# A change to a kernel

A Trainium2 kernel in raw Bass. Each change is traced through the code before it is run; then its result is given, and at the end why.

## The inputs

From the reference program:

~~~python
kernel_name = 'mk_audio_tower_d4_tok_audfeat512_r4_7ce488'
~~~

The reference program's inputs, by name, type and shape:

~~~text
x: float32 [4, 750, 128]
L0_tok_weight: float32 [128, 384]
L0_tok_bias: float32 [128]
L0_attn_expand: float32 [128, 544]
L0_attn_project: float32 [256, 128]
L0_attn_position_bias_mult: float32 []
L0_ffn_gfc1_w: float32 [128, 128]
L0_ffn_gfc1_b: float32 [128]
L0_ffn_gfc2_w: float32 [8, 128]
L0_ffn_gfc2_b: float32 [8]
L0_ffn_W1: float32 [512, 128]
L0_ffn_b1: float32 [512]
L0_ffn_W2: float32 [128, 512]
L0_ffn_b2: float32 [128]
L0_ffn_ln_g: float32 [128]
L0_ffn_ln_b: float32 [128]
L0_ffn_tv_W1: float32 [8, 512, 128]
L0_ffn_tv_b1: float32 [8, 512]
L0_ffn_tv_W2: float32 [8, 128, 512]
L0_ffn_tv_b2: float32 [8, 128]
L0_ffn_tv_ln_g: float32 [8, 128]
L0_ffn_tv_ln_b: float32 [8, 128]
L1_attn_Wq: float32 [128, 128]
L1_attn_bq: float32 [128]
L1_attn_Wk: float32 [128, 128]
L1_attn_bk: float32 [128]
L1_attn_Wv: float32 [128, 128]
L1_attn_bv: float32 [128]
L1_attn_Wo: float32 [128, 128]
L1_attn_bo: float32 [128]
L1_ffn_gate_Wk: float32 [128, 128]
L1_ffn_gate_bk: float32 [128]
L1_ffn_expert_queries: float32 [8, 128]
L1_ffn_Wqkv: float32 [8, 384, 128]
L1_ffn_bqkv: float32 [8, 384]
L1_ffn_Wo: float32 [8, 128, 128]
L1_ffn_bo: float32 [8, 128]
L1_ffn_g1: float32 [8, 128]
L1_ffn_be1: float32 [8, 128]
L1_ffn_W1: float32 [8, 512, 128]
L1_ffn_bf1: float32 [8, 512]
L1_ffn_W2: float32 [8, 128, 512]
L1_ffn_bf2: float32 [8, 128]
L1_ffn_g2: float32 [8, 128]
L1_ffn_be2: float32 [8, 128]
L2_attn_Wq: float32 [128, 128]
L2_attn_Wk: float32 [128, 128]
L2_attn_Wv: float32 [128, 128]
L2_attn_W1: float32 [16, 256]
L2_attn_b1: float32 [16]
L2_attn_W2: float32 [1, 16]
L2_attn_b2: float32 [1]
L2_ffn_attn_w: float32 [128, 1]
L2_ffn_attn_b: float32 [1]
L2_ffn_gate_w: float32 [128, 8]
L2_ffn_gate_b: float32 [8]
L2_ffn_w1: float32 [8, 128, 512]
L2_ffn_b1: float32 [8, 512]
L2_ffn_w2: float32 [8, 512, 128]
L2_ffn_b2: float32 [8, 128]
L3_attn_Wq: float32 [1024, 128]
L3_attn_Wk: float32 [1024, 128]
L3_attn_Wv: float32 [1024, 128]
L3_attn_Wo: float32 [128, 1024]
L3_ffn_gate_w: float32 [128, 8]
L3_ffn_gate_b: float32 [8]
L3_ffn_w1: float32 [8, 128, 256]
L3_ffn_b1: float32 [8, 256]
L3_ffn_w2: float32 [8, 256, 128]
L3_ffn_b2: float32 [8, 128]
~~~

## The kernel

This version passes the check below. Parts that the changes do not touch are left out, as marked.

~~~python
from contextlib import ExitStack, contextmanager
from dataclasses import dataclass
import concourse.bass as bass
from concourse import mybir
F32 = mybir.dt.float32
BF16 = mybir.dt.bfloat16
ALU = mybir.AluOpType
ACT = mybir.ActivationFunctionType
X = mybir.AxisListType.X
XY = mybir.AxisListType.XY
B, T_IN, D = 4, 750, 128
CONTEXT = 3
T = T_IN - CONTEXT + 1
P = 128
NT = (T + P - 1) // P
# ... lines 16 to 88 left out
        self.engine, self.per_turn, self.n, self.loops = engine, per_turn, {}, []
# ... lines 90 to 96 left out
    def take(self, name, count=1):
        self.n[name] = self.n.get(name, 0) + count
        return self.now(name)
    @contextmanager
    def loop(self, eng, name, turns, entered):
        before = dict(self.n)
# ... lines 103 to 188 left out
    now, before, after, keys = e < RUN, e > 0, e + 1 < RUN, e + 2 < RUN
# ... lines 190 to 265 left out
def last_attention_entries():
    out = [("query", 0, None), ("value", 0, None)]
    for e in range(E):
        for u in (5, 3, 4, 0):
            out.append(("score", e, u))
        if e + 1 < E:
            out.append(("query", e + 1, None))
        out.append(("score", e, 1))
        if e + 1 < E:
            out.append(("value", e + 1, None))
        out.append(("score", e, 2))
    return out
LAST = last_attention_entries()
LAST_AT = {entry: i for i, entry in enumerate(LAST)}
LAST_UNIT = {i: n for n, i in enumerate(i for i, entry in enumerate(LAST) if entry[0] == "score")}
SPREAD_LAG, WEIGH_LAG = 3, 4
def slot_of(entry):
    return Y_SLOT if entry[0] == "score" and causal_keys(entry[2]) <= 512 else X_SLOT
def last_entry(i):
    return LAST[i] if 0 <= i < len(LAST) else (None, None, None)
def slot_before(i):
    return max((j for j in range(i) if slot_of(LAST[j]) == slot_of(LAST[i])), default=None)
def last_attention_cost(i):
    tiles = [last_entry(i - lag)[2] for lag in (0, SPREAD_LAG, WEIGH_LAG)]
    fill, spread, weigh = (0 if u is None else u + 1 for u in tiles)
    more = {"query": 1.4, "value": 1.2}.get(last_entry(i)[0], 0.2)
# ... lines 292 to 369 left out
def audio_tower(nc, A, per_turn):
    with ExitStack() as ctx:
        def sb(name, shape, dt=F32):
            return ctx.enter_context(nc.sbuf_tensor(name, shape, dt))
        S = {name: ctx.enter_context(nc.semaphore(name)) for name in SEMAPHORES}
        ps = ctx.enter_context(nc.psum_tensor("ps", [P, 8, 512], F32))
# ... lines 376 to 489 left out
        def flat(ap):
            return ap[:, :, :].rearrange("p t d -> p (t d)")
# ... lines 492 to 526 left out
        tanh_buffers = (hid[:, 0, :], hid[:, 1, :], hid[:, 2, :], hid[:, 3, :], masked[:, 0, :], masked[:, 1, :],
                        flat(att), attT[:, :], KT[:, 0, :], KT[:, 1, :], xT[:, 0:TP], merged[:, 0:TP])
        outs2, sum2 = (masked[:, 0, :], masked[:, 1, :]), KT[:, 0, :]
        def planes4(lane, e, f):
            return (flat(lane.V[0]), flat(lane.V[1]), lane.probs[0], lane.probs[1])[2 * (e % 2) + f]
# ... lines 532 to 536 left out
        HEADS_BANK, SPREAD_BANK = 3, 4
# ... lines 538 to 540 left out
        def last_probs(lane, i):
            return (*lane.probs, more_probs)[LAST_UNIT[i] % 3]
        def last_probsT(lane, i):
            return (lane.probsT, more_probsT)[LAST_UNIT[i] % 2]
# ... lines 545 to 552 left out
        def _(sp):
# ... lines 554 to 556 left out
            sp.dma_start(flat(hid)[:, 0:2 * E * P], A["merge_rows"].broadcast_to([P, 2 * E * P]))\
# ... lines 558 to 576 left out
            def spill(first):
                for b in range(first, first + LANES):
                    sp.wait_ge(S["h_ready"], n.take("h_ready"))
                    sp.dma_start(saved["h"][b, :, :], flat(lanes[b % LANES].h)).then_inc(S["h_spilled"], 16)
                    if b + LANES < B:
                        load_x(b + LANES)
                for b in range(first, first + LANES):
                    sp.wait_ge(S["front_done"], n.take("front_done"))
                    sp.dma_start(saved["xn"][b, :, :], flat(lanes[b % LANES].xn)).then_inc(S["front_spilled"], 16)
# ... lines 586 to 589 left out
            def spill_merged(b):
                sp.wait_ge(S["merged"], n.take("merged"))
                sp.dma_start(saved["h"][b, :, :], flat(h)).then_inc(S["merged_spilled"], 16)
                sp.wait_ge(S["merged_spilled"], n.take("merged_spilled", 16))
            def load_hn(b):
                sp.dma_start(flat(tails[b % 2].hn), saved["h"][b, :, :]).then_inc(S[f"hn_loaded_{b % 2}"], 16)
# ... lines 596 to 603 left out
            def experts():
                for e in range(-1, RUN + 1):
# ... lines 606 to 609 left out
                    for what, *at in expert_steps(e):
                        n.take("ring_done", ENTRIES.get(what, 0))
                        if what == "values" and at[1] == 1:
# ... lines 613 to 620 left out
                            if first_of_stage(e - 1):
                                spill_merged(batch_of(e - 2))
                                sp.dma_start(flat(h), saved["h"][batch_of(e - 1), :, :]).then_inc(S["h_loaded"], 16)
# ... lines 624 to 630 left out
                        elif what == "merge" and at[1] == 0 and e < RUN:
                            sp.wait_ge(S["wr_free"], n.take("wr_free"))
                            load_wr(e)
                            if first_of_stage(e):
                                sp.wait_ge(S["base_ready"], n.now("base_ready"))
                                sp.dma_start(flat(xn), saved["xn"][batch_of(e), :, :]).then_inc(S["base_loaded"], 16)
# ... lines 637 to 750 left out
        def _(pe):
# ... lines 752 to 1081 left out
            def tail():
# ... lines 1083 to 1130 left out
                def spread_half(lane, k, half):
# ... lines 1132 to 1134 left out
                    mm.then_inc(S[f"spread0_{k}"], 1)
# ... lines 1136 to 1140 left out
                def taken(k):
                    pe.wait_ge(S[f"taken0_{k}"], n.take(f"taken0_{k}"))
# ... lines 1143 to 1215 left out
                def last(lane, k, i):
# ... lines 1217 to 1223 left out
                    at = i - SPREAD_LAG
                    turned_tiles = last_entry(at)[2] + 1 if last_entry(at)[0] == "score" else 0
                    def spread(half):
                        for j in range(3 * half, min(3 * half + 3, turned_tiles)):
                            mm = pe.transpose(ps[:, SPREAD_BANK, (j % 3) * P:(j % 3 + 1) * P],
                                              last_probs(lane, at)[:, j * P:(j + 1) * P], ident)
                        mm.then_inc(S[f"spread{half}_{k}"], 1)
                    what, e, u = last_entry(i - WEIGH_LAG)
                    if what == "score" and u < 3:
                        taken(k)
                    elif what == "score":
# ... lines 1235 to 1238 left out
                    if what == "score":
                        tiles = u + 1
                        if LAST_UNIT[i - WEIGH_LAG]:
                            pe.wait_ge(S[f"heads_done_{k}"], n.take(f"heads_done_{k}"))
                        slot_done(LAST_AT["value", e, None])
                        for j in range(tiles):
                            mm = pe.matmul(ps[:, HEADS_BANK, 0:D], last_probsT(lane, i - WEIGH_LAG)[:, j, :],
# ... lines 1246 to 1250 left out
                    what, e, u = entry = last_entry(i)
# ... lines 1252 to 1262 left out
                    elif what == "score":
# ... lines 1264 to 1362 left out
        def _(act):
            n = Tally("scalar", per_turn)
            def turned(dst):
                act.wait_ge(S["turned1"], n.take("turned1"))
                act.activation(dst[:, H0:T], ps[:, 5, 0:T - H0], ACT.Copy).then_inc(S["copied1"], 1)
            def turned_x(lane):
                for half, (lo, hi) in enumerate(HALVES):
                    act.wait_ge(S["xn_turned"], n.take("xn_turned"))
                    act.activation(lane.xT_[:, lo:hi], ps[:, 4 + half, 0:hi - lo], ACT.Copy)\
# ... lines 1372 to 1386 left out
            def values(dst, tiles=NT):
                for t in range(tiles):
                    act.wait_ge(S["tok_ready"], n.take("tok_ready"))
                    act.activation(dst[:, t, :], ps[:, 4 + t % 4, 0:D], ACT.Copy).then_inc(S["tok_done_a"], 1)
            def attention(spec):
# ... lines 1392 to 1399 left out
                def copy_half(u):
                    tiles = len(key_tiles(spec.keys(u)))
                    if tiles > 3:
                        act.wait_ge(S["turned1"], n.take("turned1"))
                        act.activation(flat(probsT[:, 3:tiles, :]), ps[:, 5, 0:(tiles - 3) * P], ACT.Copy)\
# ... lines 1405 to 1414 left out
            def fuse(heads):
                for i, (what, e) in enumerate(fuse_steps(heads)):
                    act.wait_ge(S["fuse_ready"], n.take("fuse_ready"))
                    dst = natural[:, e % 2, :] if what == "turned" else fused[:, e, :]
                    act.activation(dst, ps[:, i % 4, 0:dst.shape[1]], ACT.Copy).then_inc(S["fuse_done"], 1)
            def experts():
# ... lines 1421 to 1435 left out
                def shift():
# ... lines 1437 to 1440 left out
                    for lo, hi in HALVES:
                        src = entry()
                        act.activation(shift_rows[0:SHIFT * GROUP, lo:hi], src[0:SHIFT * GROUP, 0:hi - lo], ACT.Copy)\
                            .then_inc(S["ring_done"], 1)
                def lifts(half):
                    lo, hi = HALVES[half]
                    act.wait_ge(S["group_ready"], n.take("group_ready"))
                    act.activation(lift[:, lo:hi], ps[:, 6, 0:hi - lo], ACT.Copy).then_inc(S["lifted"], 1)
# ... lines 1449 to 1459 left out
                def values(x, half):
                    src = entry()
                    act.activation(V32[x % 2][:, 3 * half:3 * half + 3, :, 0:HD],
                                   src[:, 0:H0].rearrange("p (t h d) -> p t h d", t=3, h=E), ACT.Copy)\
# ... lines 1464 to 1482 left out
                        elif what == "turn_att":
                            halves(attT, ACT.Identity, bias=bv[:, 0:1])
                        elif what == "turn_x1":
                            halves(attT, ACT.Identity, scale=wr[:, WR_NORM:WR_NORM + 1],
                                   bias=wr[:, WR_NORM + 1:WR_NORM + 2])
                        elif what == "up":
                            gelu(hid[:, at[1] % FT, :], at[1] // FT, WR_BIAS + at[1] % FT)
                        elif what == "down":
                            gelu(down_out, at[1], WR_BIAS + FT)
                        elif what == "load_exp" and e < RUN:
                            load_exp()
                n.take("stacks_loaded", 2 * len(Q_PARTS) * 16)
            act.wait_ge(S["consts_loaded"], 48)
            act.activation(C("rel"), C("rel"), ACT.Sigmoid, bias=R("mult")).then_inc(S["decay_ready"], 1)
            def front(lane):
                act.wait_ge(S["lane_free"], n.take("lane_free"))
                for t in range(NT):
                    act.wait_ge(S["tok_ready"], n.take("tok_ready"))
                    act.activation(lane.h[:, t, :], ps[:, 4 + t % 4, 0:D], ACT.Relu).then_inc(S["tok_done_a"], 1)
                act.sem_inc(S["x_free"], 1)
                yield
                turned_x(lane)
                feat([(ACT.Copy, QT[0:QK0, 0, :], {}), (ACT.Copy, KT[0:QK0, 0, :], {}),
                      (ACT.Copy, hid[:, 0, :], {}), (ACT.Gelu, hid[:, 1, :], {})])
                for t in range(NT):
                    act.wait_ge(S["tok_ready"], n.take("tok_ready"))
                    act.activation(lane.y[:, t, :], ps[:, 4 + t % 4, P:2 * P], ACT.Gelu)
                    act.activation(V[:, t, :], ps[:, 4 + t % 4, 0:P], ACT.Copy).then_inc(S["tok_done_a"], 1)
                attention(LAYER0)
                turned(attT)
                n.take("tok_ready", NT)
                yield
                turned_x(lane)
                feat([(ACT.Relu, hid[:, 0, :], {"bias": C("gfc1_b"), "sums": True})], lane.half_sum)
                yield
                n.take("tok_ready")
                act.wait_ge(S["tok_ready"], n.take("tok_ready"))
                act.activation(lane.merged[:, 0:F], ps[:, 5 + lane.k, :], ACT.Copy).then_inc(S["first_merged"], 1)
                yield
                feat([(ACT.Relu, hid[:, f, :], {"bias": lane.merged_b1[:, f:f + 1]}) for f in range(FT)])
                n.take("tok_ready", NT)
                yield
                turned_x(lane)
                rb = C("rope_bias")
                feat([(ACT.Identity, hid[:, i, :], {"bias": rb[:, i:i + 1]}) for i in range(4)])
                values(V, NT + 1)
                attention(LAYER1)
                yield
                turned_x(lane)
                feat([(ACT.Identity, hid[:, 0, :], {"bias": C("gate_kb")})])
                n.take("tok_ready", NT)
                yield
            for b in range(0, B, LANES):
                in_turns(front(lanes[0]), front(lanes[1]))
            gate_exponentials(B * NT, ex_all, lg2_all)
            experts()
            def tail():
                used = {}
                def feat(k, dst, src, func, **more):
                    act.wait_ge(S[f"feat_ready_{k}"], n.take(f"feat_ready_{k}"))
                    act.activation(dst, src, func, **more).then_inc(S[f"feat_done_{k}"], 1)
                def turn(lane, k, bank):
                    act.wait_ge(S[f"turned1_{k}"], n.take(f"turned1_{k}"))
                    act.activation(lane.xT[:, H0:T], ps[:, bank + 1, 0:T - H0], ACT.Copy)\
                        .then_inc(S[f"copied1_{k}"], 1)
                def mixed(lane, k, part):
                    for i in range(4 * part, min(4 * part + 4, 6)):
                        lo, hi = HALVES[i % 2]
                        src = ps[:, 5 + i % 3, 0:hi - lo]
                        if i // 2 == 0:
                            feat(k, lane.probs[0][:, lo:hi], src, ACT.Identity, bias=C("b1_2"))
                        elif i // 2 == 1:
                            feat(k, lane.QT[1][:, lo:hi], src, ACT.Copy)
                        else:
                            feat(k, lane.QT[0][:, lo:hi], src, ACT.Copy, scale=float(D) ** -0.5)
                def exponentials(lane, k):
                    act.wait_ge(S[f"max_ready_{k}"], n.take(f"max_ready_{k}"))
                    act.activation(cut(lane.probs[0][:, 0:T], T), ps[:, 5:7, 0:T // 2], ACT.Exp, bias=lane.neg_top[:, 0:1],
                                   accum_out=lane.total[:, 0:1]).then_inc(S[f"probs_ready_{k}"], 1)
                def add(lane, k, u, q, more=False):
# ... lines 1563 to 1568 stand in the diff
                    quad, s = ADDITIVE[u][q] if u < NT else (), 4 * u + q
                    if quad and s >= TANH_SLOTS and not more:
                        act.wait_ge(S["hidden_used"], used[0] + s - TANH_SLOTS + 1)
                    first, end = (2, len(quad)) if more else (0, 2)
                    for i, (g, _) in list(enumerate(quad))[first:end]:
                        if q == 1 and u and i == 2:
                            exponentials(lane, k)
                        last = act.activation(tanh_buffers[4 * (s % TANH_SLOTS) + i][:, 0:T], lane.QT[1][:, 0:T], ACT.Tanh,
                                              bias=lane.hqb[:, u * (P // 8) + g:u * (P // 8) + g + 1])
                    if quad and more:
                        last.then_inc(S["hidden_ready"], 1)
                    elif q == 1 and not quad:
                        exponentials(lane, k)
                def pool(lane, k, i):
                    if i == 0:
                        for half, (lo, hi) in enumerate(HALVES):
                            feat(k, hid[:, 0, lo:hi], ps[:, 5 + half, 0:hi - lo], ACT.Copy)
                    elif i == 1:
                        act.wait_ge(S[f"logits_ready_{k}"], n.take(f"logits_ready_{k}"))
                        act.activation(hid[:, 1, 0:T], hid[:, 0, 0:T], ACT.Exp, bias=lane.pooled[:, 1:2],
                                       accum_out=lane.half_sum[:, 0:1]).then_inc(S[f"exps_ready_{k}"], 1)
                def gate(lane, k, tiles):
                    logits2, exps = lane.gating[1], lane.gating[2]
                    act.wait_ge(S[f"logits_ready_{k}"], n.take(f"logits_ready_{k}"))
                    act.activation(exps[:, 0:tiles, :], logits2[:, 0:tiles, :], ACT.Exp)\
                        .then_inc(S[f"exps_ready_{k}"], 1)
                def second(k, what, e, i):
                    first, bias = 2 * (FT + 1) * e, wts[:, e % 2, W2_BIAS:W2_END]
                    if what == "up2":
                        for at in (2 * i, 2 * i + 1):
                            half, f = divmod(at, FT)
                            lo, hi = HALVES[half]
                            feat(k, hid[:, f, lo:hi], ps[:, 4 + (first + at) % 4, 0:hi - lo], ACT.Gelu,
                                 bias=bias[:, f:f + 1])
                    else:
                        lo, hi = HALVES[i]
                        feat(k, outs2[e % 2][:, lo:hi], ps[:, 4 + (first + 2 * FT + i) % 4, 0:hi - lo], ACT.Gelu,
# ... lines 1606 to 1611 stand in the diff
                            .then_inc(S[f"taken1_{k}"], 1)
                    what, e, u = entry = last_entry(i)
                    if what is None:
                        return
                    n.take(f"slot_ready_{k}")
                    first = slot_banks(entry)[0]
                    if what == "score":
                        unit, keys = LAST_UNIT[i], causal_keys(u)
                        at = unit % 2
                        act.wait_ge(S[f"max_ready_{k}"], n.take(f"max_ready_{k}"))
                        act.activation(cut(last_probs(lane, i)[:, 0:keys], keys), slot_ap(entry, keys), ACT.Exp,
                                       bias=lane.neg_top[:, at:at + 1], scale=float(D) ** -0.5,
                                       accum_out=lane.total[:, unit % 4:unit % 4 + 1]).then_inc(S[f"slot_done_{k}"], 1)
                        return
                    act.wait_ge(S[f"slot_ready_{k}"], n.now(f"slot_ready_{k}"))
                    if what == "query":
                        for half, (lo, hi) in enumerate(HALVES):
                            copy = act.activation(lane.QT[e % 2][:, lo:hi], ps[:, first + half, 0:hi - lo], ACT.Copy)
                    else:
                        copy = act.activation(flat(lane.V[e % 2]).rearrange("p (a n) -> p a n", a=2),
                                              ps[:, first:first + 2, 0:H0], ACT.Copy)
                    copy.then_inc(S[f"slot_done_{k}"], 1)
                def fourth(lane, k, e, half):
                    lo, hi = HALVES[half]
                    tiles, bias = F3 // P, fourth_w[:, e, W4_BIAS:W4_END]
                    for f in range(tiles):
                        feat(k, planes4(lane, e, f)[:, lo:hi], ps[:, (4 * e + 2 * half + f) % 2, 0:hi - lo], ACT.Relu,
                             bias=bias[:, f:f + 1])
                load_exp()
                for b, part, (what, *at) in TAIL:
                    lane, k = tails[b % 2], b % 2
                    if what == "turn":
                        turn(lane, k, 0 if part == 3 else 5)
                    elif what == "mixed":
                        mixed(lane, k, *at)
                    elif what in ("add", "more"):
                        add(lane, k, *at, what == "more")
                    elif what == "pool":
                        pool(lane, k, *at)
                    elif what == "gate" and at[0] == 0:
                        gate(lane, k, 1 if part == 0 else NT)
                    elif what == "fuse":
                        fuse(at[0])
                    elif what in ("up2", "down2"):
                        second(k, what, *at)
                    elif what == "back2":
                        load_exp()
                    elif what == "last":
                        last(lane, k, *at)
                    elif what == "up4":
                        fourth(lane, k, *at)
                    elif what == "bias" and at[0] == 0:
                        feat(k, lane.QT[0][0:E, 0:4 * P], ps[0:E, 2, 0:4 * P], ACT.Copy)
                        feat(k, lane.QT[1][0:E, 0:3 * P], ps[0:E, 3, 0:3 * P], ACT.Copy)
            tail()
        @block.vector
        def _(v):
            n = Tally("vector", per_turn)
            def over(ap, tiles, width):
                return ap.unsqueeze(1).to_broadcast([P, tiles, width])
            def ready():
                v.drain().then_inc(S["operand_ready"], 1)
            def norm_parts(src, dst, measured=False, lane=lanes[0]):
                for t in range(0 if measured else NT):
                    v.bn_stats(lane.stats[:, t, :], src[:, t, :])
                    if t == 2:
                        yield
                v.drain()
                yield
                for t in range(NT):
                    v.bn_aggr(lane.mv[:, t, :], lane.stats[:, t, :])
                v.drain()
                v.tensor_scalar(lane.var, lane.mv[:, :, 1], EPS, None, ALU.add).then_inc(S["var_ready"], 1)
                yield
                v.wait_ge(S["rstd_ready"], n.take("rstd_ready"))
                for t in range(NT):
                    v.tensor_scalar(dst[:, t, :], src[:, t, :], lane.mv[:, t, 0:1], lane.rstd[:, t:t + 1],
                                    ALU.subtract, ALU.mult)
                    if t == 2:
                        yield
# ... lines 1692 to 1711 left out
            def attention(spec, dst):
# ... lines 1713 to 1725 left out
                def copy_half(u):
                    tiles = min(3, len(key_tiles(spec.keys(u))))
                    v.wait_ge(S["turned0"], n.take("turned0"))
                    v.tensor_copy(flat(probsT[:, 0:tiles, :]), ps[:, 4, 0:tiles * P]).then_inc(S["copied0"], 1)
# ... lines 1730 to 1787 left out
            def experts():
# ... lines 1789 to 1823 left out
                def add_product(base):
                    v.wait_ge(S[base], n.take(base))
                    src = entry()
                    halves = [flat(buf).rearrange("p (a n) -> p a n", a=2) for buf in (y, x1)]
# ... lines 1828 to 1879 left out
            for out, base, at in ((lng, R("ln_g"), 0), (lnb, R("ln_b"), E * P)):
                tasks = flat(hid)[:, at:at + E * P]
# ... lines 1882 to 1904 left out
            def front(lane, b):
# ... lines 1906 to 1917 left out
                v.tensor_tensor(flat(h), flat(h), flat(x1), ALU.add)
# ... lines 1919 to 1968 left out
                v.tensor_tensor(flat(h), flat(h), flat(y), ALU.add)
# ... lines 1970 to 2000 left out
            def tail():
# ... lines 2002 to 2024 left out
                def mixed(lane, k, part):
                    if part == 0:
                        pairs = flat(lane.probsT).rearrange("p (g j) -> p g j", j=8)
# ... lines 2028 to 2037 left out
                    for i in (6, 7):
                        v.wait_ge(S[f"tok_ready_{k}"], n.take(f"tok_ready_{k}"))
                        some = slice(3 * (i - 6), 3 * (i - 6) + 3)
                        v.tensor_copy(flat(lane.V[0][:, some, :]), ps[:, 5 + i % 3, 0:H0]).then_inc(S[f"tok_done_{k}"], 1)
                def weighed(b, lane, k, u):
                    if u == 0 and b != 1:
                        v.wait_ge(S[f"out_free_{k}"], n.take(f"out_free_{k}"))
                    v.wait_ge(S[f"heads_ready_{k}"], n.take(f"heads_ready_{k}"))
                    v.scalar_tensor_tensor(lane.h[:, u, :], ps[:, 7, 0:D], lane.rtotal[:, 0:1], lane.hn[:, u, :],
                                           ALU.mult, ALU.add).then_inc(S[f"heads_done_{k}"], 1)
                def peak(lane, k):
                    top, neg_top = lane.top[:, 0:1], lane.neg_top[:, 0:1]
                    v.wait_ge(S[f"scores_ready_{k}"], n.take(f"scores_ready_{k}"))
                    v.tensor_reduce(top, ps[:, 5:7, 0:T // 2], XY, ALU.max)
                    v.drain()
                    v.tensor_scalar(top, top, R("b2_2"), None, ALU.add)
                    v.drain()
                    v.tensor_tensor(neg_top, R("b2_2"), top, ALU.subtract).then_inc(S[f"max_ready_{k}"], 1)
                def take_half(lane, k, half):
                    v.wait_ge(S[f"spread0_{k}"], n.take(f"spread0_{k}"))
                    v.tensor_copy(flat(lane.probsT[:, 3 * half:3 * half + 3, :]), ps[:, 7, 0:H0])\
                        .then_inc(S[f"taken0_{k}"], 1)
                def add(b, lane, k, u, q):
                    if u == 0:
                        return
                    if q == 0:
                        if u > 1:
                            weighed(b, lane, k, u - 2)
                        peak(lane, k)
                    elif q == 2:
                        take_half(lane, k, 0)
                        v.reciprocal(lane.rtotal[:, 0:1], lane.total[:, 0:1])
                        v.drain()
                    elif q == 3:
                        take_half(lane, k, 1)
                        if u == NT:
                            weighed(b, lane, k, NT - 1)
                            v.drain().then_inc(S[f"hn_free_{k}"], 1)
                def pool(lane, k, i):
                    pooled = lane.pooled
                    if i == 0:
                        v.wait_ge(S[f"feat_done_{k}"], n.take(f"feat_done_{k}", 2))
                        v.tensor_reduce(pooled[:, 0:1], hid[:, 0, 0:T], X, ALU.max)
                        v.drain()
                        v.tensor_scalar(pooled[:, 0:1], pooled[:, 0:1], R("pool_b"), None, ALU.add)
                        v.drain()
                        v.tensor_tensor(pooled[:, 1:2], R("pool_b"), pooled[:, 0:1], ALU.subtract)\
                            .then_inc(S[f"logits_ready_{k}"], 1)
                    elif i == 1:
                        v.wait_ge(S[f"exps_ready_{k}"], n.take(f"exps_ready_{k}"))
                        v.tensor_tensor(hid[:, 2, 0:T], hid[:, 1, 0:T], lane.xT[:, 0:T], ALU.mult)
                        v.reciprocal(lane.rtotal[:, 0:1], lane.half_sum[:, 0:1])
                        v.drain()
                        v.tensor_reduce(pooled[:, 2:3], hid[:, 2, 0:T], X, ALU.add)
                        v.drain()
                        v.tensor_scalar(pooled[:, 3:4], pooled[:, 2:3], lane.rtotal[:, 0:1], None, ALU.mult)
                        v.drain()
                        v.tensor_scalar(lane.spread, ones, pooled[:, 3:4], None, ALU.mult)
                        ready(k)
                    else:
                        v.wait_ge(S[f"tok_ready_{k}"], n.take(f"tok_ready_{k}"))
                        v.tensor_tensor(lane.gating[0][:, 0, :], ps[:, 7, 0:8], R("gate_b2"), ALU.add)\
                            .then_inc(S[f"tok_done_{k}"], 1)
                        v.drain()
                def gate(lane, k, part, i):
                    if i == 0:
                        gating[k] = gating_parts(1 if part == 0 else NT, part == 0, *lane.gating, lane.gates, f"_{k}")
                    next(gating[k])
                def merge2(lane, k, e):
                    column(lane, e, 1)
                    v.wait_ge(S[f"feat_done_{k}"], n.take(f"feat_done_{k}", 2 * (FT + 1)))
                    if e == 0:
                        v.tensor_scalar(sum2[:, 0:T], outs2[0][:, 0:T], lane.gcol[:, 0:1], None, ALU.mult)
                    else:
                        v.scalar_tensor_tensor(sum2[:, 0:T], outs2[e % 2][:, 0:T], lane.gcol[:, 0:1], sum2[:, 0:T],
                                               ALU.mult, ALU.add)
                    v.drain().then_inc(S["wts_free"], 1)
                def back2(lane, k):
                    merge2(lane, k, E - 1)
                    ready(k)
                    for half in range(2):
                        v.wait_ge(S[f"tok_ready_{k}"], n.take(f"tok_ready_{k}"))
                        some = slice(3 * half, 3 * half + 3)
                        v.tensor_tensor(flat(lane.h[:, some, :]), ps[:, 5 + half, 0:H0], flat(lane.h[:, some, :]), ALU.add)\
# ... lines 2122 to 2133 stand in the diff
                        rtotal = lane.rtotal[:, unit % 2:unit % 2 + 1]
                        v.reciprocal(rtotal, lane.total[:, unit % 4:unit % 4 + 1])
                        v.drain()
                        v.wait_ge(S[f"heads_ready_{k}"], n.take(f"heads_ready_{k}"))
                        v.scalar_tensor_tensor(lane.h[:, u, :], ps[:, HEADS_BANK, 0:D], rtotal, lane.h[:, u, :],
                                               ALU.mult, ALU.add).then_inc(S[f"heads_done_{k}"], 1)
                    what, e, u = entry = last_entry(i)
                    if what is not None:
                        n.take(f"slot_ready_{k}")
                    if what == "score":
                        at, keys = LAST_UNIT[i] % 2, causal_keys(u)
                        v.wait_ge(S[f"slot_ready_{k}"], n.now(f"slot_ready_{k}"))
                        v.tensor_reduce(lane.top[:, at:at + 1], slot_ap(entry, keys), XY if keys > 512 else X, ALU.max)
                        v.drain()
                        v.tensor_scalar(lane.neg_top[:, at:at + 1], lane.top[:, at:at + 1], -float(D) ** -0.5, None,
# ... lines 2149 to 2154 stand in the diff
                        .then_inc(S[f"tok_done_{k}"], 1)
                    v.drain()
                def down4(lane, k, e, half):
                    if half == 0:
                        column(lane, e, NT)
                    v.wait_ge(S[f"tok_ready_{k}"], n.take(f"tok_ready_{k}"))
                    for i in range(3):
                        t = 3 * half + i
                        last = v.scalar_tensor_tensor(lane.h[:, t, :], ps[:, 2 + half, i * P:(i + 1) * P],
                                                      lane.gcol[:, t:t + 1], lane.h[:, t, :], ALU.mult, ALU.add)
                    last.then_inc(S[f"tok_done_{k}"], 1)
                    if half:
                        v.drain()
                v.sem_inc(S["shared_free"], 1)
                for buf in (tails[1].xT, *tails[1].QT, *tails[1].probs):
                    v.memset(buf[:, T:TP], 0.0)
                for b, part, (what, *at) in TAIL:
                    lane, k = tails[b % 2], b % 2
                    if what in ("measure", "normalise"):
                        src = lane.hn if at[0] == "hn" else lane.h
                        if what == "normalise":
                            normalise(lane, k, src)
                            continue
                        if at[0] == "hn":
                            v.wait_ge(S[f"hn_loaded_{k}"], n.take(f"hn_loaded_{k}", 16))
                        measure(lane, src)
                    elif what == "turn":
                        turn(lane, k, 0 if part == 3 else 5)
                    elif what == "mixed":
                        mixed(lane, k, *at)
                    elif what == "add":
                        add(b, lane, k, *at)
                    elif what == "pool":
                        pool(lane, k, *at)
                    elif what == "gate":
                        gate(lane, k, part, *at)
                        if part == 3 and at[0] == 1:
                            ready(k)
                    elif what == "up2" and at[0] and at[1] == 1:
                        merge2(lane, k, at[0] - 1)
                    elif what == "back2":
                        back2(lane, k)
                    elif what == "last":
                        last(lane, k, *at)
                    elif what == "logits":
                        logits(lane, k)
                    elif what == "down4":
                        down4(lane, k, *at)
                    elif what == "bias" and at[0] == 1:
                        for half in range(2):
                            v.wait_ge(S[f"tok_ready_{k}"], n.take(f"tok_ready_{k}"))
                            some = slice(3 * half, 3 * half + 3)
                            v.tensor_tensor(flat(lane.h[:, some, :]), ps[:, 2 + half, 0:H0], flat(lane.h[:, some, :]),
                                            ALU.add).then_inc(S[f"tok_done_{k}"], 1)
                        v.drain()
                    elif what == "final":
                        n.take(f"feat_done_{k}", 4 * E + 2)
                        v.drain().then_inc(S[f"h_final_{k}"], 1)
            tail()
def _layout(a):
    import numpy as np
    f32 = np.float32
    def down(w, tiles):
        return w.T.reshape(tiles, P, -1).transpose(1, 0, 2).reshape(P, -1)
    def columns(b, tiles):
        return b.reshape(tiles, P).T
    x_off = np.arange(TP)[None, :] - (NT - 1) * P - np.arange(P)[:, None]
    win = np.arange(2 * P)[None, :] - np.arange(P)[:, None]
    inv = (f32(1.0) / f32(10000.0) ** (np.arange(0, D, 2, dtype=f32) / f32(D))).astype(f32)
    freqs = np.arange(T, dtype=f32)[:, None] * inv[None, :]
    emb = np.concatenate([np.sin(freqs), np.cos(freqs)], -1).astype(f32)
    sin, cos = emb[:, ::2].T, emb[:, 1::2].T
    even_odd = np.r_[0:D:2, 1:D:2]
    odd_even = np.r_[1:D:2, 0:D:2]
    valid = np.zeros((P, TPAD), f32)
    valid[:, PAD:PAD + T] = 1.0
    exp = a["L0_attn_expand"]
    lin0, pre0 = 2 * QK0, 2 * QK0 + 2 * D
    const = {
        "ident": np.eye(P, dtype=f32), "ones": np.ones((P, P), f32),
# ... lines 2235 to 2309 left out
~~~

## The check

Each version is built for the chip and then run in the instruction-level simulator with its race detector on. The run must end, and the outputs must be finite and agree with the reference within bounds. A version can fail by a data race, a semaphore race, a deadlock, NaN or inf, wrong values, a read of memory that it has not written, or a refusal by the build. The simulator fills memory that was never written with NaN and refuses most reads of bytes that still belong to an earlier tile. The race detector takes semaphore waits and drains, with what follows from them, as order. Queue order serves between TensorE's matmuls and transposes, except in the row-tile case below; on another engine it does not order a compute instruction's write after an earlier compute instruction's read, whatever the distance. It also counts as data races, when nothing orders them, two engines on one PSUM bank and 32-partition quadrant, reads included; two matmuls from different row tiles of one tiling mode into one bank and quadrant; and two Pool instructions in which different Q7 cores both read or both write the same 16 partitions, the cores being counted from each operand's start partition. A wait on an engine's compute instruction covers its earlier compute instructions. Most reads of SBUF or PSUM bytes last written under another tensor's name are refused, padding included.

## Change 1, to the kernel above

~~~diff
--- before.py
+++ after.py
@@ -1563,6 +1563,7 @@
                     if u == 0 and q == 0 and not more:
                         act.drain()
                         used[0] = n.now("hidden_used")
+                        n.take(f"spread0_{k}", 2 * NT)
                         n.take("hidden_used", 4 * NT)
                     if q == 0 and u < 2 and not more:
                         act.wait_ge(S["query_part_ready"], n.take("query_part_ready"))
@@ -1606,6 +1607,11 @@
                              bias=bias[:, FT:FT + 1])
                 def last(lane, k, i):
                     what, e, u = last_entry(i - SPREAD_LAG)
+                    if what == "score":
+                        tiles = min(3, u + 1)
+                        act.wait_ge(S[f"spread0_{k}"], n.take(f"spread0_{k}"))
+                        act.activation(flat(last_probsT(lane, i - SPREAD_LAG)[:, 0:tiles, :]),
+                                       ps[:, SPREAD_BANK, 0:tiles * P], ACT.Copy).then_inc(S[f"taken0_{k}"], 1)
                     if what == "score" and u >= 3:
                         act.wait_ge(S[f"spread1_{k}"], n.take(f"spread1_{k}"))
                         act.activation(flat(last_probsT(lane, i - SPREAD_LAG)[:, 3:u + 1, :]), ps[:, SPREAD_BANK, 0:(u - 2) * P], ACT.Copy)\
@@ -2122,12 +2128,6 @@
                             .then_inc(S[f"tok_done_{k}"], 1)
                     v.drain()
                 def last(lane, k, i):
-                    what, e, u = last_entry(i - SPREAD_LAG)
-                    if what == "score":
-                        tiles = min(3, u + 1)
-                        v.wait_ge(S[f"spread0_{k}"], n.take(f"spread0_{k}"))
-                        v.tensor_copy(flat(last_probsT(lane, i - SPREAD_LAG)[:, 0:tiles, :]),
-                                      ps[:, SPREAD_BANK, 0:tiles * P]).then_inc(S[f"taken0_{k}"], 1)
                     what, e, u = last_entry(i - WEIGH_LAG)
                     if what == "score":
                         unit = LAST_UNIT[i - WEIGH_LAG]
@@ -2149,6 +2149,7 @@
                                         ALU.mult).then_inc(S[f"max_ready_{k}"], 1)
                     if i == len(LAST) + WEIGH_LAG - 1:
                         v.drain()
+                        n.take(f"spread0_{k}", len(LAST_UNIT))
                 def logits(lane, k):
                     v.wait_ge(S[f"tok_ready_{k}"], n.take(f"tok_ready_{k}"))
                     v.tensor_copy(lane.gating[0][:, :, :], ps[:, 3, 0:8 * NT].rearrange("p (t e) -> p t e", e=8))\
~~~

### Trace

1. Hunks in order.
   - Scalar `add`: at `u == 0 and q == 0 and not more`, the tally advances `spread0_k` by `2 * NT` = 12.
   - Scalar `last`: for a score at i-3, wait `spread0_k`, copy `ps[:, SPREAD_BANK, 0:tiles * P]` (bank 4) into tiles 0..2 of `last_probsT`, increment `taken0_k`.
   - Vector `last`: the same wait, copy and increment are removed.
   - Vector `last`, final step: tally takes `len(LAST_UNIT)` of `spread0_k`.

2. Do the counts agree? In `add`, the vector engine runs `take_half` twice for each u = 1..6, so 12 waits on `spread0_k`; scalar skips 12. In `last` there is one increment per score entry: scalar waits once each, and vector skips `len(LAST_UNIT)` at its end. The second batch on the same k starts at 12 + len(LAST_UNIT) on both tallies. The counts agree.

3. Can `taken0_k` be met by the wrong increment? Vector increments it in `add`, scalar in `last`. Scalar's increment follows a `spread0_k` that PE issues in `last`, and PE takes `taken0_k` through `taken(k)` once per score entry. The `add` side of PE is left out, but heads there need both halves. No mixed increment is visible.

4. Deadlock? With N entries, scalar step i waits for the spread of i-3, which PE issues in its own step i. For u >= 3 scalar already waited there on `spread1_k`, which follows spread0. For a score at i, exp already waited on `max_ready_k`, which vector formerly posted after its own spread0 wait. Only query/value steps gain a wait, and PE's spread of i-3 does not need the copy of i. No cycle shows.

5. Is the new operand legal? ScalarE reads PSUM and writes SBUF, and the neighbouring half-1 copy has the same form. At u=0, tiles=1, 128 columns; u=1, 256; u=5, 384. These are the ranges PE's `min(3 * half + 3, turned_tiles)` writes.

6. Does the scalar write to probsT overtake PE's read? Unit n uses buffer n % 2. Unit n-2 sits at entry i-5 or earlier, weighed in PE step i-1 or earlier. The wait on the step-i transposes covers those matmuls. For bank 4, PE runs `taken(k)` before reusing the bank for u < 3; the u >= 3 lines are partly left out, but the copy keeps its `taken0_k` increment. Before the first copy at step 5, scalar has waited on `max_ready_k` for entries 2 to 4, covering older vector accesses. This part holds.

7. What did vector lose with its wait? First, `neg_top[unit % 2]` is rewritten while exp of unit-2 might still read it. Entries run 0 query, 1 value, 2 u5, 3 u3, 4 u4, 5 u0, 6 query, 7 u1, 8 value, 9 u2. Slots alternate, so `slot_before(i)` is i-2: 4→2, 5→3, 7→5, 9→7. The fill lines are left out, but a refilled slot needs its old content consumed. `slot_ready_k` then covers the exp of unit-2. In the final group u0, u1, u2 all use Y, so coverage reaches i-1 for the last two.

8. Second, `v.reciprocal(rtotal, lane.total[...])` for entry i-4 stands before the `heads_ready_k` wait. Is exp(i-4) ordered before it? At i=6, `slot_ready` of 5 covers entry 3. At i=7, step 6 is a query, but `slot_ready` of 5 still covers entry 3 exactly. At i=9, `slot_ready` of 7 covers 5. At the tail, `slot_ready` of N-1 covers N-2, enough through step N+2.

9. Step N+3 reads the total of N-1. The old spread0 wait at N+2 covered it; now the last wait is `heads_ready_k` for N-2. PE step N+2 must have waited on exp(N-1) for its transposes. If `spread(0)` stands before the heads matmul, `heads_ready_k` carries that order. The calls are left out; `spread` is defined ahead of the weigh block, and a four-line gap precedes the matmul, room for `taken1`, a slot wait and `spread(0)`. That placement is likely, not proven.

10. Correction to step 7's scope: exp also rewrites `probs[unit % 3]` while PE may transpose unit-3. Scalar's own spread0 wait in the same step now orders that directly. Its `total[unit % 4]` rewrite still follows `max_ready_k`, after vector's reciprocal.

11. Later users of probsT on vector follow its `heads_ready_k` wait, which covers PE's `taken0_k` wait and thus the scalar copy.

12. Forecast: a pass. The riskiest access is the final reciprocal of `lane.total`, closed by `v.wait_ge(S[f"heads_ready_{k}"], ...)` of the preceding step if PE spreads before weighing. Should that order be reversed, a data race would be the first failure.

Verdict before the run: it passes the check (chance of passing: 77 in 100).

### Result

The version passed the check. It also gave the right result on a Trainium2 chip.

## Why change 1 passed

A near version failed with a data race:

~~~text
PsumBankConflict: PSUM bank conflict (core 0): Activation READ(ps) and the earlier PE WRITE(ps) both use PSUM bank 4, partitions 0-31, and nothing orders them: the earlier instruction is PE instruction #13057 and engine Activation is only synchronized with PE instructions through #13054.
Prior Instruction I-21917 :  PE Matmult out=[dt.float32@ps_set+2304:[[4096, 128], [1, 128]]] in=[dt.float32@const_set:[[8405, 128], [1, 128]], dt.float32@probs_set+256:[[1536, 128], [1, 128]]] start_tensor_calc=True stop_tensor_calc=True is_transpose=True tile_size=(128, 128) tile_position=(0, 0)  update:S[spread0_0]++1
[cut]
~~~

From that version to this one:

~~~diff
--- before.py
+++ after.py
@@ -1564,4 +1564,5 @@
                         act.drain()
                         used[0] = n.now("hidden_used")
+                        n.take(f"spread0_{k}", 2 * NT)
                         n.take("hidden_used", 4 * NT)
                     if q == 0 and u < 2 and not more:
@@ -2149,4 +2150,5 @@
                     if i == len(LAST) + WEIGH_LAG - 1:
                         v.drain()
+                        n.take(f"spread0_{k}", len(LAST_UNIT))
                 def logits(lane, k):
                     v.wait_ge(S[f"tok_ready_{k}"], n.take(f"tok_ready_{k}"))
~~~

The weakest point is the count in the scalar engine's new wait, `act.wait_ge(S[f"spread0_{k}"], n.take(f"spread0_{k}"))`. Each engine keeps its own `Tally`, the semaphore is cumulative, and earlier in the batch PE raises `spread0_k` for the vector engine's `take_half`: two halves for each u from 1 to 6, twelve increments. Scalar never waits on those, so `n.take(f"spread0_{k}", 2 * NT)` must move its count past them. Scalar's first wait in `last` then asks for 13, which only PE's first spread in `last` can supply.

The near version lacked this line. Its first wait there would ask for 1, already met, so the copy could read bank 4 while PE still transposed into it. The message fits: Activation reads bank 4, and the unordered PE write at `ps_set+2304` is the third 128-column tile of that bank and carries `S[spread0_0]++1`. That the reader is the new copy is likely; the message does not print it.

The vector line `n.take(f"spread0_{k}", len(LAST_UNIT))` is the mirror image: without it the vector waits of the second batch on the same k would be too low. That failure alone was not run. The rule, that a cumulative wait must count every earlier increment, comes from the code.

The trace in hindsight. Step 2 decided it: it recounted 12 skipped increments on scalar, and one per score entry on vector, and found both tallies level for the second batch.

Two steps are false in part. Step 4 says "Only query/value steps gain a wait", but the three steps after the last entry, N to N+2, gain one too: there i-3 is u0, u1 and u2, for which scalar had no `spread1_k` wait and has no exp. The pass shows that no deadlock followed.

Step 10 says "Scalar's own spread0 wait in the same step now orders that directly". At entry 9 (u2), i-3 is entry 6, a query, so step 9 has no such wait; the tile reused is that of entry 4, whose spread was waited on at step 7. The order still holds.

Steps 7 and 8 rested on `causal_keys` and the slot handshake, and step 9 on PE's call order, all left out. The pass settles those doubts for the simulator's detector, and the chip result was right too.

To carry over. When a wait on a cumulative semaphore moves from one engine to another, recount each engine's own tally: the new waiter must skip earlier increments meant for the old one, and the old waiter must skip those now consumed elsewhere before it waits again.
